# Four-layer conditioned transformer: adaptive layernorm, sixteen-head attention and MLP

A Trainium2 kernel in raw Bass, and a series of changes to it. Each change is traced through the code, then its result is given.

The kernel runs four transformer layers on two batches of 512 tokens, with adaptive layernorm, softmax attention over sixteen heads of width 9, and an MLP. A host-side plan lists steps such as mod, gates, stack, xhat, spread, qk, max, exp, copy, shuffle, norm, proj and w2, and every engine walks that one list in order, issuing only its own share of each step. Matmuls write the PSUM rings `ringA` (two slots) and `ringB` (three slots) and the single-bank accumulator `ctxP`, which the scalar engine copies into `ctxS` for the vector engine to normalise. Work on different engines is ordered by counting semaphores, such as `a_ready` and `a_free` for the rings, and loads carry semaphores that step by 16. Scratch is reused: `ctxS` and `sums` first serve the modulation sums, and the second slots of `w_qk` and `w_1` first hold the gate weights.

## The inputs

The reference program's inputs, by name, type and shape:

~~~text
x: float32 [2, 512, 144]
cond_1152: float32 [2, 144]
L0_cond_Wq: float32 [144, 144]
L0_cond_Wk: float32 [144, 144]
L0_cond_Wv: float32 [144, 144]
L0_cond_Wp: float32 [144, 144]
L0_cond_bp: float32 [144]
L0_cond_W1: float32 [144, 576]
L0_cond_b1: float32 [576]
L0_cond_W2: float32 [576, 144]
L0_cond_b2: float32 [144]
L0_cond_Wa: float32 [144, 864]
L0_cond_ba: float32 [864]
L1_cond_w_qkv: float32 [144, 432]
L1_cond_b_qkv: float32 [432]
L1_cond_w_proj: float32 [144, 144]
L1_cond_b_proj: float32 [144]
L1_cond_w_fc1: float32 [144, 576]
L1_cond_b_fc1: float32 [576]
L1_cond_w_fc2: float32 [576, 144]
L1_cond_b_fc2: float32 [144]
L1_cond_w_ada: float32 [144, 864]
L1_cond_b_ada: float32 [864]
L2_cond_W_qkv: float32 [144, 432]
L2_cond_b_qkv: float32 [432]
L2_cond_W_proj: float32 [144, 144]
L2_cond_b_proj: float32 [144]
L2_cond_W_fc1: float32 [144, 576]
L2_cond_b_fc1: float32 [576]
L2_cond_W_fc2: float32 [576, 144]
L2_cond_b_fc2: float32 [144]
L2_cond_W_ada: float32 [144, 864]
L2_cond_b_ada: float32 [864]
L3_cond_ln1_w: float32 [144]
L3_cond_ln1_b: float32 [144]
L3_cond_wq: float32 [144, 144]
L3_cond_wk: float32 [144, 144]
L3_cond_wv: float32 [144, 144]
L3_cond_wo: float32 [144, 144]
L3_cond_wo_b: float32 [144]
L3_cond_ln2_w: float32 [144]
L3_cond_ln2_b: float32 [144]
L3_cond_fc1_w: float32 [144, 576]
L3_cond_fc1_b: float32 [576]
L3_cond_fc2_w: float32 [576, 144]
L3_cond_fc2_b: float32 [144]
L3_cond_ada_w: float32 [144, 864]
L3_cond_ada_b: float32 [864]
~~~

## The kernel

This version passes the check below. Parts that the changes do not touch are left out, as marked.

~~~python
from contextlib import ExitStack
import concourse.bass as bass
from concourse import mybir
F32 = mybir.dt.float32
F32R = mybir.dt.float32r
BF16 = mybir.dt.bfloat16
ACT = mybir.ActivationFunctionType
ALU = mybir.AluOpType
AX_X = mybir.AxisListType.X
P = 128
LAYERS = 4
B, T, D = 2, 512, 144
HEADS = 16
HD = D // HEADS
HID = 4 * D
TT = T // P
QUAD = 4
GROUPS = HEADS // QUAD
DREM = D - P
REM = 3 * DREM + 2
SROWS = 3 * HD
MROW = SROWS
PADD = 32
SUM = 2 * HD
HT = -(-HID // P)
HLAST = HID - (HT - 1) * P
AT = {"copy": 1, "recip0": 2, "recip1": 2, "norm0": 3, "proj0": 4, "recip2": 3, "recip3": 4, "norm1": 5, "proj1": 6,
      "xhat": 8, "spread": 9, "w1": 10, "w20": 13, "w21": 14, "next_xhat": 16, "entry": 17, "stack": 29}
ENTRY = (1, 2, 3, 4, 8, 9, 10, 11, 6, 7)
GG0 = (0, 7, 8, 9, 11, 10, 13)
MOD, GATES, STACK1 = (6, 10, 14), (8, 12, 16, 20), 30
FIRST_LEAD = 10
SHIFT_AFTER = 1
PACE = (1, 0, 1, 0, 1, 0, 1, 1, 0, 1, 2, 2, 1, 2, 2, 1, 1, 1, 1, 1, 1, 1, 1, 1, 1, 1, 1, 1, 1, 1, 1, 1)
FIRST_PACE = (1, 1, 1, 2) + (1,) * 28
UNITS = [(l, b, g) for l in range(LAYERS) for b in range(B) for g in range(GROUPS)]
QUARTERS = TT * len(UNITS)
EPS = (1e-6, 1e-6, 1e-6, 1e-5)
MLP_FUNC = (ACT.Silu, ACT.Gelu_apprx_tanh, ACT.Gelu_apprx_tanh, ACT.Gelu)
NEG = -1e30
MODS = 4
NC = 8 + MODS * B
NR = 2 * GROUPS * P + D + HID
SCALE = HD ** -0.5
class Step:
    def __init__(self, kind, a, bj, n, l=0, b=0, half=0, side=0, gg=0, p=0, u=0, t=0, e=None, m=None):
        self.kind, self.a, self.bj, self.n = kind, a, bj, n
        self.l, self.b, self.half = l, b, half
        self.side, self.gg, self.p = side, gg, p
        self.u, self.t, self.e, self.m = u, t, e, m
def make_plan():
# ... lines 52 to 54 left out
    exps_last = set()
    def add(kind, a=0, bb=0, **k):
        plan.append(Step(kind, jobs["a"], jobs["b"], made.get(kind, 0), **k))
        jobs["a"] += a
        jobs["b"] += bb
        made[kind] = made.get(kind, 0) + 1
        if kind == "split":
            side = "split_k" if k["side"] else "split_q"
            made[side] = made.get(side, 0) + 1
    def chain(l, b):
        at = {}
        def put(key, kind, **k):
            at.setdefault(AT[key], []).append((kind, k))
        put("copy", "copy", b=b, gg=1)
        put("copy", "shuffle", gg=1)
        for p in range(TT):
            put(f"recip{p}", "recip", p=p)
            if p % 2:
                put(f"norm{p // 2}", "norm", l=l, b=b, gg=1, p=p // 2)
                put(f"proj{p // 2}", "proj", a=1, l=l, b=b, p=p // 2)
        put("xhat", "xhat", l=l, b=b, half=1)
        put("spread", "spread", bb=2, l=l, b=b, half=1)
        for m in range(HT):
            at.setdefault(AT["w1"] + m // 3, []).append(("w1", dict(bb=1, l=l, b=b, p=m)))
        exps_last.add(8 * GROUPS * (B * l + b + 1) + AT["w1"] + 1)
        for p in range(2):
            put(f"w2{p}", "w2", a=1, l=l, b=b, p=p)
        if l + 1 < LAYERS:
            put("next_xhat", "xhat", l=l + 1, b=b, half=0)
            for k, v in entry(l + 1, b).items():
                at.setdefault(AT["entry"] + k, []).extend(v)
        if b == B - 1 and l + 2 < LAYERS:
            put("stack", "stack", l=l + 2)
        return at
    def entry(l, b):
        at = {0: [("spread", dict(bb=2, l=l, b=b, half=0))]}
        for i, side in enumerate((0, 1) * GROUPS):
            at.setdefault(ENTRY[i], []).append(("qk", dict(bb=1, l=l, b=b, side=side, gg=i // 2)))
            at.setdefault(ENTRY[i] + 1, []).append(("split", dict(b=b, side=side, gg=i // 2)))
        for p in range(2):
            at.setdefault(ENTRY[8 + p], []).append(("v", dict(bb=1, l=l, b=b, p=p)))
        return at
    def place(first, pieces):
        for h, steps in pieces.items():
            dense.setdefault(first + h, []).extend(steps)
    dense = {}
    add("stats", b=0)
    add("mod", l=0)
    add("xhat", l=0, b=0, half=0)
    add("stack", l=0)
    first = entry(0, 0)
    for h in sorted(first):
        if h <= ENTRY[3] + 1:
            for kind, k in first[h]:
                add(kind, **k)
        else:
            dense.setdefault(h - ENTRY[3] - 10, []).extend(first[h])
    for l in range(1, LAYERS):
        dense.setdefault(MOD[l - 1], []).append(("mod", dict(l=l)))
    for l in range(LAYERS):
        dense.setdefault(GATES[l], []).append(("gates", dict(a=1, l=l)))
    place(-3, {0: [("stats", dict(b=1))]})
    place(1, {0: [("xhat", dict(l=0, b=1, half=0))]})
    place(STACK1, {0: [("stack", dict(l=1))]})
    place(2, entry(0, 1))
    for l in range(LAYERS):
        for b in range(B):
            own = 8 * GROUPS * (B * l + b)
            place(own + 17, {0: [("copy", dict(b=b, gg=0))]})
            place(own + 17, {GG0[0]: [("shuffle", dict(gg=0))]})
            for p in range(TT):
# ... lines 126 to 160 left out
def span(l, tile):
    return P * tile if l == 0 else 0
def program(nc, A, out):
    plan = make_plan()
    ctx = ExitStack()
    with ctx:
        def sb(name, shape, dt=F32):
            return ctx.enter_context(nc.sbuf_tensor(name, shape, dt))
        def sem(name):
            return ctx.enter_context(nc.semaphore(name))
        X = sb("X", [P, B * TT, D])
# ... lines 172 to 186 left out
        mod = sb("mod", [P, LAYERS, MODS, B])
        modr = sb("modr", [REM, LAYERS, MODS, B])
        lnw = sb("lnw", [P, 4])
        lnwr = sb("lnwr", [REM, 4])
        gate = sb("gate", [P, LAYERS, 2, B, D])
        consts = sb("consts", [P, NC])
        spare = sb("spare", [P, LAYERS])
        ident = sb("ident", [P, P])
        identb = sb("identb", [P, P], BF16)
        maskS = sb("maskS", [P, P], BF16)
        maskT = sb("maskT", [P, P], BF16)
        half = sb("half", [P, TT])
        Qs = sb("Qs", [P, B, GROUPS, T], F32R)
        Ks = sb("Ks", [P, B, GROUPS, T], F32R)
        Qz = sb("Qz", [P, 2, QUAD, T], F32R)
        Kz = sb("Kz", [P, 2, QUAD, T], F32R)
        V = sb("V", [P, B, TT, HEADS, PADD])
        probs = sb("probs", [P, 2 * QUAD, T])
        NM = MODS * (D + 1)
# ... lines 206 to 222 left out
        XE = 180
# ... lines 224 to 232 left out
        gates_w = [w_1[:, 1, 0:2 * D]] + [
            w_qk[:, 1, :, :, :].rearrange("p a b c -> p (a b c)")[:, i * 2 * D:(i + 1) * 2 * D] for i in range(3)]
        ringA = ctx.enter_context(nc.psum_tensor("ringA", [P, 2, 2, T], F32))
        ringB = ctx.enter_context(nc.psum_tensor("ringB", [P, 3, T], F32))
        ctxP = ctx.enter_context(nc.psum_tensor("ctxP", [P, T], F32))
        small_in = sem("small_in")
        x_in = sem("x_in")
        w_in = [sem(f"w_in{l}") for l in range(LAYERS)]
        raw_in = sem("raw_in")
        c_in = sem("c_in")
        ada_in = [sem(f"ada_in{l}") for l in range(LAYERS)]
        gate_in = sem("gate_in")
        prod_ok = sem("prod_ok")
        ones_ok = sem("ones_ok")
        prod_used = sem("prod_used")
        cleared = sem("cleared")
        consts_ok = sem("consts_ok")
        pool_ops = sem("pool_ops")
        dve_ops = sem("dve_ops")
        silu_c = sem("silu_c")
        silu_b = sem("silu_b")
        mod_ok = sem("mod_ok")
        w_rounded = sem("w_rounded")
        w_ok = sem("w_ok")
        a_ready, a_free = sem("a_ready"), sem("a_free")
        b_ready, b_free = sem("b_ready"), sem("b_free")
# ... lines 259 to 298 left out
        block = ctx.enter_context(nc.Block())
        def load(eng, semaphore, dst, src, counter, i=0):
            eng.dma_start(dst, src).then_inc(semaphore, 16)
            counter[i] += 16
        def load_qkr(eng, l):
            if l >= 2:
                eng.wait_ge(b_ready, qk_done[l - 2, B - 1])
            if l > 0:
                eng.wait_ge(w_ok, l)
            load(eng, raw_in, raw_r[:, :], A["w_r"][l], n_raw)
            load(eng, w_in[l], w_qk[:, l % 2, :, :, :].rearrange("p s g c -> p (s g c)"), A["w_qk"][l], n_w, l)
        def load_w1(eng, l):
            if l >= 2:
                eng.wait_ge(b_ready, w1_done[l - 2, B - 1])
            load(eng, w_in[l], w_1[:, l % 2, :], A["w_1"][l], n_w, l)
        def load_rest(eng, l):
            load(eng, w_in[l], w_v[:, l, :], A["w_v"][l], n_w, l)
            load(eng, w_in[l], w_p[:, l, :, :], A["w_p"][l], n_w, l)
            load(eng, w_in[l], w_2[:, l, :, :], A["w_2"][l], n_w, l)
        def load_ada(eng, l):
            load(eng, ada_in[l], adaT[:, l, :], A["adaT_main"][l], n_ada, l)
            load(eng, ada_in[l], adaT3[l], A["adaT_rem"][l], n_ada, l)
        @block.sync
        def _(sp):
            x_v = A["x"].rearrange("b (t p) d -> p (b t) d", p=P)
            load_ada(sp, 0)
            sp.dma_start(X[:, :, :], x_v).then_inc(x_in, 16)
            load_qkr(sp, 0)
            for l in range(1, LAYERS):
                load_ada(sp, l)
            for l in range(LAYERS):
                load(sp, gate_in, gates_w[l], A["ada_main"][l], n_gate)
            load(sp, gate_in, adar, A["ada_rem"], n_gate)
            load_rest(sp, 0)
            load_w1(sp, 0)
            def apart(what, u):
                l, b, g = UNITS[u]
                src, dst, sems, side = (Qs, Qz, qz_in, 0) if what == "q" else (Ks, Kz, kz_in, 1)
                sp.wait_ge(qk_ok, qk_job[l, b, side, g].n + 1)
                if u < 2:
                    sp.wait_ge(apart_zero, 1)
                elif what == "q":
                    sp.wait_ge(a_ready, scores_before[4 * (u - 2) + 3])
                else:
                    sp.wait_ge(b_ready, exps_before[4 * (u - 2) + 3])
                for j in range(QUAD):
                    rows = slice(PADD * j, PADD * (j + 1))
                    sp.dma_start(dst[rows, u % 2, j, :].bitcast(F32),
                                 src[rows, b, g, :].bitcast(F32)).then_inc(sems[u % 2], 16)
            requested = projected = stacked = 0
            moved = {"q": 0, "k": 0}
            split, used = {"q": 0, "k": 0}, {"q": 0, "k": 0}
            for s in plan:
# ... lines 352 to 361 left out
                if s.kind == "gates" and s.l == LAYERS - 1:
                    sp.wait_ge(a_ready, gates_done)
                    load_qkr(sp, 1)
                    load_w1(sp, 1)
                    requested = 2
                    for l in range(1, LAYERS):
                        sp.wait_ge(mod_ok, l + 1)
                        load_rest(sp, l)
                projected += s.kind == "qk" and s.b == B - 1 and s.gg == GROUPS - 1 and s.side == 1
# ... lines 371 to 378 left out
            for i in range(2 * B):
                tiles = slice(i * half_batch, (i + 1) * half_batch)
                sp.wait_ge(x_done, i + 1)
                sp.dma_start(out_v[:, tiles, :], X[:, tiles, :]).then_inc(stored, 16)
            sp.wait_ge(stored, 2 * B * 16)
        @block.scalar
        def _(act):
            load(act, c_in, cB[:, :, :], A["c"].rearrange("b (a d) -> a b d", a=1).broadcast_to([P, B, D]), n_c)
            load(act, c_in, cT[:, :], A["c_main"], n_c)
            load(act, c_in, cR[:, :], A["c_rem"], n_c)
            load(act, small_in, consts[:, :], A["consts"], n_small)
            load(act, small_in, lnw[:, :], A["ln_main"], n_small)
            load(act, small_in, lnwr[:, :], A["ln_rem"], n_small)
            load(act, small_in, modr[3 * DREM:REM, :, :, :].rearrange("p a b c -> p (a b c)"),
                 A["modones"], n_small)
            act.wait_ge(c_in, n_c[0])
            nc.scalar.activation(sB[:, :, 0:D], cB[:, :, :], ACT.Silu).then_inc(silu_c, 1)
            nc.scalar.activation(sT[:, :], cT[:, :], ACT.Silu).then_inc(silu_c, 1)
            nc.scalar.activation(sR[:, :], cR[:, :], ACT.Silu).then_inc(silu_c, 1)
            for s in plan:
                if s.kind == "exp" and s.e is not None:
                    l, b, g = UNITS[s.e // TT]
                    kt = s.e % TT
                    q0 = span(l, kt)
                    base = min(q0, T - 2 * P)
                    for i in range(2):
                        job = s.bj + i
                        j = 2 * s.p + i
                        act.wait_ge(b_ready, job + 1)
                        if s.e < 2 and j == 0:
                            act.wait_ge(mod_ok, 1)
                        if s.e >= 2:
                            act.wait_ge(pv_done, s.e - 1)
                        nc.scalar.activation(probs[:, QUAD * (s.e % 2) + j, q0:T],
                                             ringB[:, job % 3, q0 - base:T - base],
                                             ACT.Exp, scale=SCALE).then_inc(b_free, 1)
                elif s.kind == "spread":
                    v0 = 2 * s.half
                    act.wait_ge(mod_ok, s.l + 1)
                    act.wait_ge(b_ready, s.bj + 1)
                    if s.n >= 1:
                        act.wait_ge(hrem_ok, s.n)
                    for to in (yrem, hrnd):
                        last = nc.scalar.activation(to[:, :], ringB[0:REM, s.bj % 3, :], ACT.Identity,
                                                    scale=modr[:, s.l, v0 + 1, s.b:s.b + 1],
                                                    bias=modr[:, s.l, v0, s.b:s.b + 1])
                    last.then_inc(b_free, 1)
                    act.wait_ge(b_ready, s.bj + 2)
                    nc.scalar.activation(hmain[:, :], ringB[:, (s.bj + 1) % 3, :], ACT.Identity,
                                         scale=mod[:, s.l, v0 + 1, s.b:s.b + 1],
                                         bias=mod[:, s.l, v0, s.b:s.b + 1]).then_inc(b_free, 1)
                elif s.kind == "stack":
                    act.wait_ge(raw_in, 16 * (s.l + 1))
                    if s.l >= 2:
                        act.wait_ge(b_ready, w1_done[s.l - 2, B - 1])
                    nc.scalar.activation(w_r[:, s.l % 2, :], raw_r[:, :], ACT.Copy).then_inc(w_rounded, 1)
                elif s.kind == "qk":
                    act.wait_ge(b_ready, s.bj + 1)
                    if s.n >= 2:
                        act.wait_ge(qk_ok, s.n - 1)
                    nc.scalar.activation(part[:, s.n % 2, :], ringB[:, s.bj % 3, :], ACT.Copy)
                    nc.scalar.activation(full[:, s.n % 2, :], ringB[:, s.bj % 3, :], ACT.Copy).then_inc(b_free, 1)
                elif s.kind == "copy":
                    act.wait_ge(pv_done, 8 * (s.n + 1))
                    if s.n:
                        act.wait_ge(norm_ok, 2 * s.n)
                    if s.n == 0:
                        act.wait_ge(mod_ok, LAYERS)
                    nc.scalar.activation(ctxS[:, :], ctxP[:, :], ACT.Copy).then_inc(ctx_free, 1)
                elif s.kind == "xhat":
                    act.wait_ge(nmr_ok, s.n + 1)
                    if s.n >= 1:
                        act.wait_ge(b_ready, ln_steps[s.n - 1].bj + 2)
                    for tt in range(TT):
                        last = nc.scalar.activation(xe[:, tt, 0:P], X[:, s.b * TT + tt, 0:P], ACT.Identity,
                                                    scale=rstd[:, tt:tt + 1], bias=nmr[:, tt:tt + 1])
                    last.then_inc(xmain_ok, 1)
                elif s.kind == "v":
                    act.wait_ge(b_ready, s.bj + 1)
                    if s.n == 0:
                        act.wait_ge(cleared, 1)
                    for k in range(2):
                        tt = 2 * s.p + k
# ... lines 462 to 469 left out
                elif s.kind == "w1":
                    rows = P if s.p < HT - 1 else HLAST
                    act.wait_ge(b_ready, s.bj + 1)
                    if s.n == 0:
                        act.wait_ge(ones_ok, 1)
                    nc.scalar.activation(hid[0:rows, s.p, :], ringB[0:rows, s.bj % 3, :],
                                         MLP_FUNC[s.l]).then_inc(b_free, 1)
        @block.gpsimd
        def _(pool):
            done = [0]
            def then(ins):
                done[0] += 1
                return ins.then_inc(pool_ops, 1)
            def settled():
                pool.wait_ge(pool_ops, done[0])
            then(nc.gpsimd.memset(half[:, :], -0.5))
            then(nc.gpsimd.memset(xe[:, :, D + 2 * DREM:XE], 0.0))
            for m in (ident, identb, maskS, maskT):
                then(nc.gpsimd.memset(m[:, :], 0.0))
            settled()
            for m in (ident, identb):
                then(nc.gpsimd.affine_select(out=m[:, :], in_=m[:, :], compare_op=ALU.not_equal, fill=1.0,
                                             base=0, pattern=[[-1, P]], channel_multiplier=1))
            then(nc.gpsimd.affine_select(out=maskS[:, :], in_=maskS[:, :], compare_op=ALU.is_ge, fill=NEG,
                                         base=0, pattern=[[-1, P]], channel_multiplier=1))
            then(nc.gpsimd.affine_select(out=maskT[:, :], in_=maskT[:, :], compare_op=ALU.is_ge, fill=NEG,
                                         base=0, pattern=[[1, P]], channel_multiplier=-1))
            settled()
            nc.gpsimd.memset(sB[:, :, D:D + 1], 1.0).then_inc(consts_ok, 1)
            pool.wait_ge(consts_ok, 1)
            def products(l):
                pool.wait_ge(ada_in[l], n_ada[l])
                for b in range(B):
                    if l:
                        pool.wait_ge(prod_used, B * (l - 1) + b + 1)
                    s_b = sB[:, b, :].rearrange("p (a k) -> p a k", a=1).broadcast_to([P, MODS, D + 1])
                    nc.gpsimd.tensor_tensor(prods[b].rearrange("p (v k) -> p v k", v=MODS),
                                            adaT[:, l, :].rearrange("p (v k) -> p v k", v=MODS), s_b,
                                            ALU.mult).then_inc(prod_ok, 1)
            def power(s):
                pool.wait_ge(stats_ok, s.n + 1)
                if s.n >= 1:
                    pool.wait_ge(xhat_ok, s.n)
                    pool.wait_ge(xmain_ok, s.n)
                nc.gpsimd.tensor_tensor(rstd[:, :], ve[:, :], half[:, :], ALU.pow).then_inc(rstd_ok, 1)
            pool.wait_ge(silu_c, 3)
            products(0)
            power(plan_xhat[0])
            then(nc.gpsimd.memset(V[:, :, :, :, HD:PADD], 0.0))
            then(nc.gpsimd.memset(V[:, :, :, :, 0:HD], 0.0))
            settled()
            for b in range(B):
                for sx in range(2):
                    v = V[:, b, :, :, SUM + sx:SUM + sx + 1].rearrange("p t (g s j) c -> p s (t g) (j c)", g=2, s=2)
                    then(nc.gpsimd.memset(v[:, sx], 1.0))
            settled()
            nc.gpsimd.memset(mrow[:, :, :], 0.0).then_inc(cleared, 1)
            then(nc.gpsimd.memset(Qz[:, :, :, :].bitcast(F32), 0.0))
            nc.gpsimd.memset(Kz[:, :, :, :].bitcast(F32), 0.0).then_inc(apart_zero, 1)
            for s in plan:
                if s.kind == "xhat" and s.n >= 1:
                    power(s)
                elif s.kind == "mod" and s.l >= 1:
                    products(s.l)
                    if s.l == LAYERS - 1:
                        pool.wait_ge(prod_ok, B * LAYERS)
                        nc.gpsimd.memset(hid[HLAST:HLAST + 1, HT - 1, :], 1.0).then_inc(ones_ok, 1)
                        pool.wait_ge(ones_ok, 1)
        @block.vector
        def _(dve):
            done = [0]
            def then(ins):
                done[0] += 1
                return ins.then_inc(dve_ops, 1)
            def settled():
                dve.wait_ge(dve_ops, done[0])
            dve.wait_ge(silu_c, 3)
            dve.wait_ge(consts_ok, 1)
            dve.wait_ge(small_in, n_small[0])
            then(nc.vector.tensor_scalar(sR[:, :], sR[:, :], consts[:, 4:5], consts[:, 5:6], ALU.mult, ALU.add))
            settled()
            then(nc.vector.tensor_copy(sTb[:, :, :], sT[:, :].rearrange("p (b a) -> p b a", a=1).broadcast_to([P, B, P])))
            nc.vector.tensor_copy(sRb[:, :, :], sR[:, :].rearrange("p (b a) -> p b a", a=1).broadcast_to(
                [P, B, P])).then_inc(silu_b, 1)
            def modulation(s):
                dve.wait_ge(ada_in[s.l], n_ada[s.l])
                for b in range(B):
                    for i, buf in enumerate((ctxS, sums)):
                        n = 2 * (D + 1)
                        s_b = sB[0:3 * DREM, b, :].rearrange("p (a k) -> p a k", a=1).broadcast_to(
                            [3 * DREM, 2, D + 1])
                        then(nc.vector.tensor_tensor(
                            buf[0:3 * DREM, 0:n].rearrange("p (v k) -> p v k", v=2),
                            adaT3[s.l][:, i * n:(i + 1) * n].rearrange("p (v k) -> p v k", v=2), s_b, ALU.mult))
                        shares[i] = done[0]
                    for i, buf in enumerate((ctxS, sums)):
                        dve.wait_ge(dve_ops, shares[i])
                        then(nc.vector.tensor_reduce(
                            modr[0:3 * DREM, s.l, 2 * i:2 * i + 2, b],
                            buf[0:3 * DREM, 0:n].rearrange("p (v k) -> p v k", v=2), AX_X, ALU.add))
                    dve.wait_ge(prod_ok, B * s.l + b + 1)
                    nc.vector.tensor_reduce(
                        mod[:, s.l, :, b], prods[b].rearrange("p (v k) -> p v k", v=MODS),
                        AX_X, ALU.add).then_inc(prod_used, 1)
                    settled()
                dve.wait_ge(prod_used, B * (s.l + 1))
                plus = consts[:, 8:8 + MODS * B]
                for rows, dst in ((P, mod), (3 * DREM, modr)):
                    cols = dst[0:rows, s.l, :, :].rearrange("p v b -> p (v b)")
                    then(nc.vector.tensor_tensor(cols, cols, plus[0:rows, :], ALU.add))
                settled()
                if s.l == LAYERS - 1:
                    for dst, wb in ((mod, lnw), (modr[0:3 * DREM], lnwr[0:3 * DREM])):
                        for h in range(2):
                            sh, sc = dst[:, s.l, 2 * h, :], dst[:, s.l, 2 * h + 1, :]
                            then(nc.vector.scalar_tensor_tensor(out=sh, in0=sc, scalar=wb[:, 2 * h:2 * h + 1],
                                                                in1=sh, op0=ALU.mult, op1=ALU.add))
                            settled()
                            then(nc.vector.tensor_scalar(sc, sc, wb[:, 2 * h + 1:2 * h + 2], None, ALU.mult))
                    settled()
                nc.vector.memset(spare[:, s.l:s.l + 1], 0.0).then_inc(mod_ok, 1)
            def statistics(b, tiles):
                for tt in tiles:
                    then(nc.vector.bn_stats(st[:, tt, :], X[:, b * TT + tt, :]))
            def aggregate(tiles):
                for tt in tiles:
                    then(nc.vector.bn_aggr(mv[:, tt, :], st[:, tt, :]))
            def variances(l):
                nc.vector.tensor_scalar(ve[:, :], mv[:, :, 1], EPS[l], None, ALU.add).then_inc(stats_ok, 1)
            def normalise(s):
                dve.wait_ge(rstd_ok, s.n + 1)
                if s.n >= 1:
                    dve.wait_ge(xmain_ok, s.n)
                nc.vector.scalar_tensor_tensor(out=nmr[:, :], in0=mv[:, :, 0], scalar=-1.0, in1=rstd[:, :],
                                               op0=ALU.mult, op1=ALU.mult).then_inc(nmr_ok, 1)
                if s.n >= 1:
                    dve.wait_ge(b_ready, ln_steps[s.n - 1].bj + 2)
# ... lines 607 to 614 left out
            def residual(s, h):
# ... lines 616 to 623 left out
                nc.vector.tensor_tensor(part_, ringA[:, s.a % 2, 0, 0:2 * D].rearrange("p (a d) -> p a d", d=D), g,
                                        ALU.mult).then_inc(a_free, 1)
                if s.p == 1 and not last_use:
                    dve.wait_ge(dve_ops, added[0])
# ... lines 628 to 632 left out
                if last_use:
                    add.then_inc(x_done, 1)
                    return
                then(add)
# ... lines 637 to 647 left out
            added = [0]
            shuffled = [0]
            inverted = [0]
            norms = 0
            for s in plan:
                if s.kind == "stats":
                    dve.wait_ge(x_in, 16)
                    if s.n > 0:
                        dve.wait_ge(xhat_ok, s.n)
                    statistics(s.b, range(TT))
                    settled()
                    aggregate(range(TT))
                    settled()
                    variances(0)
                elif s.kind == "mod":
                    modulation(s)
                elif s.kind == "gates":
                    dve.wait_ge(a_ready, s.a + 1)
                    to = gate[:, s.l, :, :, :].rearrange("p h b d -> p (h b d)")
                    then(nc.vector.tensor_copy(to[:, 0:3 * D], ringA[:, s.a % 2, 0, 0:3 * D]))
                    nc.vector.tensor_copy(to[:, 3 * D:4 * D], ringA[:, s.a % 2, 1, 0:D]).then_inc(a_free, 1)
                    settled()
                elif s.kind == "stack":
                    dve.wait_ge(w_rounded, s.l + 1)
                    nc.vector.scalar_tensor_tensor(out=w_r[:, s.l % 2, :], in0=w_r[:, s.l % 2, :].bitcast(F32),
                                                   scalar=consts[0:REM, 3:4], in1=raw_r[:, :],
                                                   op0=ALU.mult, op1=ALU.add).then_inc(w_ok, 1)
                elif s.kind == "max":
                    l, b, g = UNITS[s.m // TT]
                    qt = s.m % TT
# ... lines 678 to 695 left out
                elif s.kind == "shift":
                    l, b, g = UNITS[s.u]
                    dve.wait_ge(a_ready, s.a + 1)
                    nc.vector.tensor_tensor(Qs[:, b, g, :], ringA[:, s.a % 2, 0, :], Qs[:, b, g, :].bitcast(F32),
                                            ALU.add).then_inc(a_free, 1)
                elif s.kind == "xhat":
                    normalise(s)
                elif s.kind == "spread":
                    dve.wait_ge(b_free, s.bj + 1)
                    nc.vector.scalar_tensor_tensor(out=hrem[:, :], in0=hrnd[:, :].bitcast(F32),
                                                   scalar=consts[0:REM, 2:3], in1=yrem[:, :],
                                                   op0=ALU.mult, op1=ALU.add).then_inc(hrem_ok, 1)
                elif s.kind == "split":
                    dve.wait_ge(b_free, qk_steps[s.n].bj + 1)
                    dst = (Ks if s.side else Qs)[:, s.b, s.gg, :]
                    nc.vector.scalar_tensor_tensor(out=dst, in0=part[:, s.n % 2, :].bitcast(F32),
                                                   scalar=consts[:, s.side:s.side + 1],
                                                   in1=full[:, s.n % 2, :], op0=ALU.mult,
                                                   op1=ALU.add).then_inc(qk_ok, 1)
                elif s.kind == "shuffle":
                    dve.wait_ge(ctx_free, s.n + 1)
                    if norms:
                        dve.wait_ge(norm_ok, norms)
                    mask = [SUM + 1 if HD <= i < 2 * HD or i == SUM + 1 else SUM for i in range(PADD)]
                    nc.vector.stream_shuffle(sums[:, :], ctxS[:, :], mask).then_inc(sums_ok, 1)
                    shuffled[0] = s.n + 1
                elif s.kind == "recip":
                    cols = slice(s.p * P, (s.p + 1) * P)
                    dve.wait_ge(sums_ok, shuffled[0])
                    then(nc.vector.reciprocal(sums[:, cols], sums[:, cols]))
                    inverted[0] = done[0]
                elif s.kind == "norm":
                    cols = slice(s.p * 2 * P, (s.p + 1) * 2 * P)
                    dve.wait_ge(dve_ops, inverted[0])
                    nc.vector.tensor_tensor(ctxN[:, s.gg, cols], ctxS[:, cols], sums[:, cols],
                                            ALU.mult).then_inc(norm_ok, 1)
                    norms += 1
                elif s.kind == "proj":
                    residual(s, 0)
                elif s.kind == "w2":
                    residual(s, 1)
        @block.tensor
        def _(pe):
            def mm(out_, lhsT, rhs, start, stop):
                return nc.tensor.matmul(out_, lhsT, rhs, start=start, stop=stop)
            def claim_a(job):
                if job >= 2:
                    pe.wait_ge(a_free, job - 1)
            def claim_b(job):
                if job >= 3:
                    pe.wait_ge(b_free, job - 2)
            C_V = 2 * GROUPS * P
            C_1 = C_V + D
            def weights(s):
                pe.wait_ge(w_ok, s.l + 1)
                pe.wait_ge(w_in[s.l], n_w[s.l])
            pe.wait_ge(silu_b, 1)
            pe.wait_ge(silu_c, 3)
            for s in plan:
                if s.kind == "gates":
                    claim_a(s.a)
                    pe.wait_ge(gate_in, n_gate[0])
                    rows = slice(PADD * s.l, PADD * s.l + DREM + 1)
                    for h in range(2):
                        for b in range(B):
                            k, at = divmod(h * B + b, 3)
                            o = ringA[:, s.a % 2, k, at * D:(at + 1) * D]
                            mm(o, sTb[:, b, :], gates_w[s.l][:, h * D:(h + 1) * D], True, False)
                            last = mm(o, sRb[rows, b, :], adar[rows, h * D:(h + 1) * D], False, True)
                    last.then_inc(a_ready, 1)
                elif s.kind == "shift":
                    claim_a(s.a)
                    pe.wait_ge(mrow_ok, s.u + 1)
                    for qt in range(TT):
                        last = mm(ringA[:, s.a % 2, 0, qt * P:(qt + 1) * P], mrow[:, qt, :], identb[:, :], True, True)
                    last.then_inc(a_ready, 1)
                elif s.kind == "exp":
                    def score_t(i):
# ... lines 774 to 781 left out
                        if kt == 0 and j == 0:
                            pe.wait_ge(a_free, shift_job[unit] + 1)
                            pe.wait_ge(kz_in[unit % 2], 16 * QUAD * (unit // 2 + 1))
                        last = mm(ringB[:, job % 3, 0:T - base], Kz[:, unit % 2, j, kt * P:(kt + 1) * P],
                                  Qs[:, b, g, base:T], True, l > 0)
# ... lines 787 to 790 left out
                    def weigh():
# ... lines 792 to 794 left out
                        q0 = span(l, kt)
                        pe.wait_ge(b_free, exps_before[e])
                        if kt == 0 and g == 0:
                            pe.wait_ge(b_free, v_done[l, b])
                        if kt == 0 and g % 2 == 0 and e >= 8:
                            pe.wait_ge(ctx_free, e // 8)
                        for j in range(QUAD):
                            last = mm(ctxP[PADD * j:PADD * (j + 1), q0:T], V[:, b, kt, QUAD * g + j, :],
                                      probs[:, QUAD * (e % 2) + j, q0:T], g % 2 == 0 and kt == 0,
                                      g % 2 == 1 and kt == TT - 1)
                        last.then_inc(pv_done, 1)
                    if s.e is not None:
                        score_t(0)
# ... lines 808 to 811 left out
                elif s.kind == "max":
# ... lines 813 to 817 left out
                    if qt == 0 and s.p == 0:
                        pe.wait_ge(qk_ok, qk_job[l, b, 1, g].n + 1)
                        pe.wait_ge(qz_in[unit % 2], 16 * QUAD * (unit // 2 + 1))
                    for i in range(2):
                        j = 2 * s.p + i
# ... lines 823 to 828 left out
                elif s.kind == "proj":
                    claim_a(s.a)
                    weights(s)
                    pe.wait_ge(norm_ok, norm_done[s.l, s.b, s.p])
                    for k in range(2):
                        tt = 2 * s.p + k
# ... lines 835 to 838 left out
                elif s.kind == "spread":
                    if s.n == 0:
                        pe.wait_ge(consts_ok, 1)
                    pe.wait_ge(xhat_ok, s.n + 1)
                    for i, (c0, rows) in enumerate(((P, REM), (0, P))):
                        claim_b(s.bj + i)
                        if i:
                            pe.wait_ge(xmain_ok, s.n + 1)
                        for tt in range(TT):
                            last = nc.tensor.transpose(ringB[0:rows, (s.bj + i) % 3, tt * P:(tt + 1) * P],
                                                       xe[:, tt, c0:c0 + rows], ident[:, :])
                        last.then_inc(b_ready, 1)
                elif s.kind == "qk":
                    claim_b(s.bj)
                    weights(s)
                    ln = ln_job[s.l, s.b, 0]
                    pe.wait_ge(b_free, ln.bj + 2)
                    pe.wait_ge(hrem_ok, ln.n + 1)
                    mm(ringB[:, s.bj % 3, :], w_qk[:, s.l % 2, s.side, s.gg, :], hmain[:, :], True, False)
                    at = (GROUPS * s.side + s.gg) * P
# ... lines 859 to 867 left out
                elif s.kind == "w1":
                    ln = ln_job[s.l, s.b, 1]
                    weights(s)
                    pe.wait_ge(b_free, ln.bj + 2)
                    pe.wait_ge(hrem_ok, ln.n + 1)
                    m = s.p
                    rows = P if m < HT - 1 else HLAST
# ... lines 875 to 879 left out
                elif s.kind == "w2":
                    claim_a(s.a)
                    pe.wait_ge(ones_ok, 1)
                    pe.wait_ge(b_free, w1_done[s.l, s.b])
                    for i in range(2):
                        tt = 2 * s.p + i
# ... lines 886 to 891 left out
def kernel(**inputs):
# ... lines 893 to 895 left out
    I = {name: np.asarray(a) for name, a in inputs.items()}
# ... lines 897 to 908 left out
    def stack(w):
        s = np.zeros((w.shape[0], HEADS, PADD), w.dtype)
        s[:, :, 0:SROWS] = np.tile(w.reshape(-1, HEADS, HD), (1, 1, 3))
        return s.reshape(-1, HEADS * PADD)
# ... lines 913 to 959 left out
    for name, a in {"x": I["x"], "c_main": I["cond_1152"].T[0:P], "c_rem": c_rem, "ln_main": ln[0:P],
# ... lines 961 to 966 left out
        args[name] = nc.dram_tensor(f"in_{name}", a.shape, mybir.dt.from_np(a.dtype), kind="ExternalInput").ap()
    out = nc.dram_tensor("out_x", (B, T, D), F32, kind="ExternalOutput").ap()
# ... lines 969 to 971 left out
~~~

## The check

Each version is built for the chip and then run in the instruction-level simulator with its race detector on. The run must end, and the outputs must be finite and agree with the reference within bounds. A version can fail by a data race (a PSUM bank conflict among them), a semaphore race, a deadlock, NaN or inf, wrong values, a read of memory that it has not written, or a refusal by the build. The simulator fills memory that was never written with NaN and refuses most reads of bytes that still belong to an earlier tile.

## Change 1, to the kernel above

~~~diff
--- before.py
+++ after.py
@@ -27,8 +27,8 @@
 AT = {"copy": 1, "recip0": 2, "recip1": 2, "norm0": 3, "proj0": 4, "recip2": 3, "recip3": 4, "norm1": 5, "proj1": 6,
       "xhat": 8, "spread": 9, "w1": 10, "w20": 13, "w21": 14, "next_xhat": 16, "entry": 17, "stack": 29}
 ENTRY = (1, 2, 3, 4, 8, 9, 10, 11, 6, 7)
-GG0 = (0, 7, 8, 9, 11, 10, 13)
-MOD, GATES, STACK1 = (6, 10, 14), (8, 12, 16, 20), 30
+GG0 = (6, 7, 8, 9, 11, 10, 13)
+MOD, GATES = (1, 3, 5), (2, 4, 6, 8)
 FIRST_LEAD = 10
 SHIFT_AFTER = 1
 PACE = (1, 0, 1, 0, 1, 0, 1, 1, 0, 1, 2, 2, 1, 2, 2, 1, 1, 1, 1, 1, 1, 1, 1, 1, 1, 1, 1, 1, 1, 1, 1, 1)
@@ -100,8 +100,8 @@
     dense = {}
     add("stats", b=0)
     add("mod", l=0)
+    add("stack", l=0)
     add("xhat", l=0, b=0, half=0)
-    add("stack", l=0)
     first = entry(0, 0)
     for h in sorted(first):
         if h <= ENTRY[3] + 1:
@@ -110,12 +110,11 @@
         else:
             dense.setdefault(h - ENTRY[3] - 10, []).extend(first[h])
     for l in range(1, LAYERS):
-        dense.setdefault(MOD[l - 1], []).append(("mod", dict(l=l)))
+        dense.setdefault(MOD[l - 1] - FIRST_LEAD, []).append(("mod", dict(l=l)))
     for l in range(LAYERS):
-        dense.setdefault(GATES[l], []).append(("gates", dict(a=1, l=l)))
+        dense.setdefault(GATES[l] - FIRST_LEAD, []).append(("gates", dict(a=1, l=l)))
     place(-3, {0: [("stats", dict(b=1))]})
-    place(1, {0: [("xhat", dict(l=0, b=1, half=0))]})
-    place(STACK1, {0: [("stack", dict(l=1))]})
+    place(1, {0: [("xhat", dict(l=0, b=1, half=0)), ("stack", dict(l=1))]})
     place(2, entry(0, 1))
     for l in range(LAYERS):
         for b in range(B):
~~~

This change plans the later mod steps and all gates steps before the main stream, swaps the first stack and xhat, brings layer 1's stack forward, and delays the GG0 shuffle. Two things are to be checked: whether every semaphore the moved steps wait on is raised by work not queued behind them, and whether ctxS and sums keep their values from each write to its last read.

A mod step waits in `modulation` for `ada_in[l]`, loaded ahead of the sync engine's plan loop, and for `dve.wait_ge(prod_ok, B * s.l + b + 1)`. `products(l)` raises that count on gpsimd in the same step; its own wait, `prod_used` at `B * (l - 1) + b + 1`, belongs to the previous layer's mod. The mods sit at keys -9, -7, -5 and the gates at -8, -6, -4, -2. A gates step needs `gate_in`, loaded before the loop, `silu_b` from the vector prologue, and `a_free` of the job two back. Layer 1's stack, now at key 1, waits for `raw_in` at 32; sync issues that load at the last gates step, key -2, behind `w_ok` at 1 from stack 0. Stack 0 needs the first `raw_in` load and, on the vector engine, the `w_rounded` that the scalar engine raises in the same step. Every wait points to earlier work.

`ctxS` and `sums` are scratch until the fourth mod. The first copy has `act.wait_ge(mod_ok, LAYERS)`, so it overwrites `ctxS` after all four. Each later copy waits for `norm_ok` at `2 * s.n`, and each later shuffle for `norms`. Moving the shuffle from offset 0 to 6 keeps it ahead of every other `GG0` entry, the least being 7.

Verdict: it passes the check.

Result: the version passed the check.

## Change 2, on top of change 1

~~~diff
--- before.py
+++ after.py
@@ -189,7 +189,7 @@
         lnwr = sb("lnwr", [REM, 4])
         gate = sb("gate", [P, LAYERS, 2, B, D])
         consts = sb("consts", [P, NC])
-        spare = sb("spare", [P, LAYERS])
+        spare = sb("spare", [P, LAYERS + 1])
         ident = sb("ident", [P, P])
         identb = sb("identb", [P, P], BF16)
         maskS = sb("maskS", [P, P], BF16)
@@ -235,7 +235,7 @@
         ringB = ctx.enter_context(nc.psum_tensor("ringB", [P, 3, T], F32))
         ctxP = ctx.enter_context(nc.psum_tensor("ctxP", [P, T], F32))
         small_in = sem("small_in")
-        x_in = sem("x_in")
+        x_in = [sem(f"x_in{b}") for b in range(B)]
         w_in = [sem(f"w_in{l}") for l in range(LAYERS)]
         raw_in = sem("raw_in")
         c_in = sem("c_in")
@@ -248,6 +248,7 @@
         consts_ok = sem("consts_ok")
         pool_ops = sem("pool_ops")
         dve_ops = sem("dve_ops")
+        half_ok = sem("half_ok")
         silu_c = sem("silu_c")
         silu_b = sem("silu_b")
         mod_ok = sem("mod_ok")
@@ -320,9 +321,10 @@
         @block.sync
         def _(sp):
             x_v = A["x"].rearrange("b (t p) d -> p (b t) d", p=P)
+            sp.dma_start(X[:, 0:TT, :], x_v[:, 0:TT, :]).then_inc(x_in[0], 16)
             load_ada(sp, 0)
-            sp.dma_start(X[:, :, :], x_v).then_inc(x_in, 16)
             load_qkr(sp, 0)
+            sp.dma_start(X[:, TT:B * TT, :], x_v[:, TT:B * TT, :]).then_inc(x_in[1], 16)
             for l in range(1, LAYERS):
                 load_ada(sp, l)
             for l in range(LAYERS):
@@ -383,15 +385,18 @@
         @block.scalar
         def _(act):
             load(act, c_in, cB[:, :, :], A["c"].rearrange("b (a d) -> a b d", a=1).broadcast_to([P, B, D]), n_c)
-            load(act, c_in, cT[:, :], A["c_main"], n_c)
-            load(act, c_in, cR[:, :], A["c_rem"], n_c)
+            load(act, small_in, cT[:, :], A["c_main"], n_small)
+            load(act, small_in, cR[:, :], A["c_rem"], n_small)
             load(act, small_in, consts[:, :], A["consts"], n_small)
             load(act, small_in, lnw[:, :], A["ln_main"], n_small)
             load(act, small_in, lnwr[:, :], A["ln_rem"], n_small)
             load(act, small_in, modr[3 * DREM:REM, :, :, :].rearrange("p a b c -> p (a b c)"),
                  A["modones"], n_small)
+            act.wait_ge(half_ok, 1)
+            nc.scalar.activation(spare[:, LAYERS:LAYERS + 1], half[:, 0:1], ACT.Silu)
             act.wait_ge(c_in, n_c[0])
             nc.scalar.activation(sB[:, :, 0:D], cB[:, :, :], ACT.Silu).then_inc(silu_c, 1)
+            act.wait_ge(small_in, n_small[0])
             nc.scalar.activation(sT[:, :], cT[:, :], ACT.Silu).then_inc(silu_c, 1)
             nc.scalar.activation(sR[:, :], cR[:, :], ACT.Silu).then_inc(silu_c, 1)
             for s in plan:
@@ -481,7 +486,7 @@
                 return ins.then_inc(pool_ops, 1)
             def settled():
                 pool.wait_ge(pool_ops, done[0])
-            then(nc.gpsimd.memset(half[:, :], -0.5))
+            nc.gpsimd.memset(half[:, :], -0.5).then_inc(half_ok, 1)
             then(nc.gpsimd.memset(xe[:, :, D + 2 * DREM:XE], 0.0))
             for m in (ident, identb, maskS, maskT):
                 then(nc.gpsimd.memset(m[:, :], 0.0))
@@ -511,7 +516,7 @@
                     pool.wait_ge(xhat_ok, s.n)
                     pool.wait_ge(xmain_ok, s.n)
                 nc.gpsimd.tensor_tensor(rstd[:, :], ve[:, :], half[:, :], ALU.pow).then_inc(rstd_ok, 1)
-            pool.wait_ge(silu_c, 3)
+            pool.wait_ge(silu_c, 1)
             products(0)
             power(plan_xhat[0])
             then(nc.gpsimd.memset(V[:, :, :, :, HD:PADD], 0.0))
@@ -542,16 +547,23 @@
                 return ins.then_inc(dve_ops, 1)
             def settled():
                 dve.wait_ge(dve_ops, done[0])
-            dve.wait_ge(silu_c, 3)
-            dve.wait_ge(consts_ok, 1)
-            dve.wait_ge(small_in, n_small[0])
-            then(nc.vector.tensor_scalar(sR[:, :], sR[:, :], consts[:, 4:5], consts[:, 5:6], ALU.mult, ALU.add))
-            settled()
-            then(nc.vector.tensor_copy(sTb[:, :, :], sT[:, :].rearrange("p (b a) -> p b a", a=1).broadcast_to([P, B, P])))
-            nc.vector.tensor_copy(sRb[:, :, :], sR[:, :].rearrange("p (b a) -> p b a", a=1).broadcast_to(
-                [P, B, P])).then_inc(silu_b, 1)
+            def spread_silu():
+                dve.wait_ge(silu_c, 3)
+                then(nc.vector.tensor_scalar(sR[:, :], sR[:, :], consts[:, 4:5], consts[:, 5:6],
+                                             ALU.mult, ALU.add))
+                settled()
+                for dst, src in ((sTb, sT), (sRb, sR)):
+                    cols = src[:, :].rearrange("p (b a) -> p b a", a=1).broadcast_to([P, B, P])
+                    if dst is sTb:
+                        then(nc.vector.tensor_copy(dst[:, :, :], cols))
+                    else:
+                        nc.vector.tensor_copy(dst[:, :, :], cols).then_inc(silu_b, 1)
             def modulation(s):
                 dve.wait_ge(ada_in[s.l], n_ada[s.l])
+                if s.l == 0:
+                    dve.wait_ge(silu_c, 1)
+                    dve.wait_ge(consts_ok, 1)
+                    dve.wait_ge(small_in, n_small[0])
                 for b in range(B):
                     for i, buf in enumerate((ctxS, sums)):
                         n = 2 * (D + 1)
@@ -650,7 +662,7 @@
             norms = 0
             for s in plan:
                 if s.kind == "stats":
-                    dve.wait_ge(x_in, 16)
+                    dve.wait_ge(x_in[s.b], 16)
                     if s.n > 0:
                         dve.wait_ge(xhat_ok, s.n)
                     statistics(s.b, range(TT))
@@ -667,6 +679,8 @@
                     nc.vector.tensor_copy(to[:, 3 * D:4 * D], ringA[:, s.a % 2, 1, 0:D]).then_inc(a_free, 1)
                     settled()
                 elif s.kind == "stack":
+                    if s.l == 0:
+                        spread_silu()
                     dve.wait_ge(w_rounded, s.l + 1)
                     nc.vector.scalar_tensor_tensor(out=w_r[:, s.l % 2, :], in0=w_r[:, s.l % 2, :].bitcast(F32),
                                                    scalar=consts[0:REM, 3:4], in1=raw_r[:, :],
@@ -748,12 +762,11 @@
             def weights(s):
                 pe.wait_ge(w_ok, s.l + 1)
                 pe.wait_ge(w_in[s.l], n_w[s.l])
-            pe.wait_ge(silu_b, 1)
-            pe.wait_ge(silu_c, 3)
             for s in plan:
                 if s.kind == "gates":
                     claim_a(s.a)
                     pe.wait_ge(gate_in, n_gate[0])
+                    pe.wait_ge(silu_b, 1)
                     rows = slice(PADD * s.l, PADD * s.l + DREM + 1)
                     for h in range(2):
                         for b in range(B):
~~~

This change splits the X load per batch, moves cT and cR to small_in, warms up Silu, and defers the sR, sTb and sRb work into spread_silu. Two things are to be checked: whether the memset of half is ordered before power reads it without its pool_ops count, and whether sTb and sRb are complete before the gates matmuls without a circular wait.

The memset of `half` now raises `half_ok`. On the scalar queue `act.wait_ge(half_ok, 1)` stands ahead of the `sB` activation, whose completion takes `silu_c` to 1. Gpsimd passes `pool.wait_ge(silu_c, 1)` before `power(plan_xhat[0])`, so its `ALU.pow` reads `half` after the memset by way of `half_ok` and `silu_c`. `done[0]` and `pool_ops` each lose one count, so the `settled()` waits still match.

`spread_silu` runs in layer 0's stack step, third in the plan, and waits for `silu_c` at 3. The scalar engine reaches 3 ahead of its plan loop, after 16 on `c_in` and 96 on `small_in` from six loads; none of these needs the vector engine. `settled()` closes the scaling of `sR`, then `sTb` and `sRb` are copied, and the second copy raises `silu_b`. These two copies, their order and the increment on the second are those of the kernel above, which passes with them, and the Trainium skill's page "PSUM — Partial Sum Buffer" calls the vector queue strict FIFO, so that count covers `sTb` as before.

The gates matmuls stand behind `pe.wait_ge(silu_b, 1)`, and all gates steps are planned after stack 0, so no circle forms.

Verdict: it passes the check.

Result: the version passed the check.

## Change 3, to the kernel above

~~~diff
--- before.py
+++ after.py
@@ -713,7 +713,7 @@
                                                    in1=full[:, s.n % 2, :], op0=ALU.mult,
                                                    op1=ALU.add).then_inc(qk_ok, 1)
                 elif s.kind == "shuffle":
-                    dve.wait_ge(ctx_free, s.n + 1)
+                    dve.wait_ge(pv_done, 8 * (s.n + 1))
                     if norms:
                         dve.wait_ge(norm_ok, norms)
                     mask = [SUM + 1 if HD <= i < 2 * HD or i == SUM + 1 else SUM for i in range(PADD)]
~~~

This change makes the shuffle step wait on pv_done instead of ctx_free before stream_shuffle reads ctxS. Two things are to be checked: whether the scalar engine's copy into ctxS is complete when stream_shuffle reads it, and whether the norm step's later read of ctxS is still ordered after that copy.

The matmuls of `weigh` raise `pv_done` once per key tile, so a pair of head groups gives 2 x 4 = 8. The copy step waits for `act.wait_ge(pv_done, 8 * (s.n + 1))`, then writes `ctxS` from `ctxP` and raises `ctx_free` on completion. The shuffle step now has `dve.wait_ge(pv_done, 8 * (s.n + 1))`, the same count. With `s.n` at 0 the eighth increment releases both engines, since the copy's further wait, `mod_ok` at `LAYERS`, is met by mod steps planned earlier. `norms` is still 0, so the second wait is skipped, and `stream_shuffle` can read all 512 columns of `ctxS` while the scalar engine is writing them. The read and the write have no order, and the sums can be taken from what that buffer held before the copy.

The norm step waits for `dve.wait_ge(dve_ops, inverted[0])`, a count from recip; recip waits for `sums_ok`, which the shuffle raises. All of that is vector work, and the shuffle's `ctx_free` wait was what tied the chain to the copy. The norm's read of `ctxS` loses that tie as well, but it is queued behind the shuffle, so the shuffle's read is the first to race.

Verdict: it fails with a data race.

Result: the version failed with a data race.

~~~text
RaceCondition: Single-core race (core 0)
READ(ctxS) without proper synchronization with prior op WRITE(ctxS) which is Activation instruction #126, but this READ is only synchronized with Activation instructions through #122.
Prior Instruction I-736 : ACT Activation wait:S[mod_ok]>=4 out=[dt.float32@ctxS_set:[[512, 128], [1, 512]]] in=[dt.float32@ctxP_set:[[512, 128], [1, 512]], 0, 1, 0] func=ActivationFunctionType.Copy  update:S[ctx_free]++1
Current Instruction I-3191 : DVE StreamShuffle wait:S[pv_done]>=8 out=[dt.float32@sums_set:[[512, 128], [1, 512]]] in=[dt.float32@ctxS_set:[[512, 128], [1, 512]]] mask=(18, 18, 18, 18, 18, 18, 18, 18, 18, 19, 19, 19, 19, 19, 19, 19, 19, 19, 18, 19, 18, 18, 18, 18, 18, 18, 18, 18, 18, 18, 18, 18)  update:S[sums_ok]++1
~~~

## Change 4, on top of change 2

~~~diff
--- before.py
+++ after.py
@@ -24,11 +24,13 @@
 SUM = 2 * HD
 HT = -(-HID // P)
 HLAST = HID - (HT - 1) * P
-AT = {"copy": 1, "recip0": 2, "recip1": 2, "norm0": 3, "proj0": 4, "recip2": 3, "recip3": 4, "norm1": 5, "proj1": 6,
+AT_MOST = {"copy": 1, "recip0": 2, "recip1": 2, "norm0": 3, "proj0": 4, "recip2": 3, "recip3": 4, "norm1": 5, "proj1": 6,
       "xhat": 8, "spread": 9, "w1": 10, "w20": 13, "w21": 14, "next_xhat": 16, "entry": 17, "stack": 29}
+AT_LAST = {"copy": 1, "recip0": 2, "recip1": 2, "norm0": 2, "recip2": 3, "recip3": 3, "norm1": 3, "proj0": 4, "proj1": 4,
+           "xhat": 5, "spread": 6, "w1": 7, "w20": 9, "w21": 9}
 ENTRY = (1, 2, 3, 4, 8, 9, 10, 11, 6, 7)
-GG0 = (6, 7, 8, 9, 11, 10, 13)
-MOD, GATES = (1, 3, 5), (2, 4, 6, 8)
+GG0 = (0, 7, 8, 9, 11, 10, 13)
+MOD, GATES, STACK1 = (6, 10, 14), (8, 12, 16, 20), 30
 FIRST_LEAD = 10
 SHIFT_AFTER = 1
 PACE = (1, 0, 1, 0, 1, 0, 1, 1, 0, 1, 2, 2, 1, 2, 2, 1, 1, 1, 1, 1, 1, 1, 1, 1, 1, 1, 1, 1, 1, 1, 1, 1)
@@ -63,6 +65,7 @@
             made[side] = made.get(side, 0) + 1
     def chain(l, b):
         at = {}
+        AT = AT_LAST if (l, b) == (LAYERS - 1, B - 1) else AT_MOST
         def put(key, kind, **k):
             at.setdefault(AT[key], []).append((kind, k))
         put("copy", "copy", b=b, gg=1)
@@ -100,8 +103,8 @@
     dense = {}
     add("stats", b=0)
     add("mod", l=0)
+    add("xhat", l=0, b=0, half=0)
     add("stack", l=0)
-    add("xhat", l=0, b=0, half=0)
     first = entry(0, 0)
     for h in sorted(first):
         if h <= ENTRY[3] + 1:
@@ -110,11 +113,12 @@
         else:
             dense.setdefault(h - ENTRY[3] - 10, []).extend(first[h])
     for l in range(1, LAYERS):
-        dense.setdefault(MOD[l - 1] - FIRST_LEAD, []).append(("mod", dict(l=l)))
+        dense.setdefault(MOD[l - 1], []).append(("mod", dict(l=l)))
     for l in range(LAYERS):
-        dense.setdefault(GATES[l] - FIRST_LEAD, []).append(("gates", dict(a=1, l=l)))
+        dense.setdefault(GATES[l], []).append(("gates", dict(a=1, l=l)))
     place(-3, {0: [("stats", dict(b=1))]})
-    place(1, {0: [("xhat", dict(l=0, b=1, half=0)), ("stack", dict(l=1))]})
+    place(1, {0: [("xhat", dict(l=0, b=1, half=0))]})
+    place(STACK1, {0: [("stack", dict(l=1))]})
     place(2, entry(0, 1))
     for l in range(LAYERS):
         for b in range(B):
~~~

This change restores the kernel's earlier placement of mod, gates, stack and xhat, and gives the last chain a tighter table, AT_LAST. Two things are to be checked: whether AT_LAST keeps every step of the last chain behind its producers with no circular wait, and whether spread_silu, called from layer 0's stack step, raises silu_b before the gates steps need it without blocking the vector queue.

In `AT_LAST` copy and shuffle keep key 1. Key 2 holds recip0, recip1, norm0 in the order in which `chain` appends them, key 3 holds recip2, recip3, norm1, and key 4 holds proj0, proj1. Xhat is at 5 and spread at 6. `HT` is 5, so `AT["w1"] + m // 3` gives 7 for three w1 steps and 8 for two; both w2 steps are at 9. The last chain has `l + 1 < LAYERS` and `l + 2 < LAYERS` false, so the keys missing from the table are never looked up. Norm waits on `inverted[0]` after its two recips, proj on `norm_ok`, spread on `xhat_ok` and `xmain_ok`, and w2 on `w1_done`. Each wait names an earlier step, and proj0 with proj1 needs two `ringA` slots, which exist.

The first four planned steps are stats, mod, xhat and stack of layer 0. There `spread_silu` waits for `silu_c` at 3, which the scalar engine raises before its plan loop from `half_ok`, `c_in` and `small_in`, without the vector engine. `silu_b` rises once. The first gates step, at key 8, meets `pe.wait_ge(silu_b, 1)` behind it.

Verdict: it passes the check.

Result: the version passed the check.

## Change 5, to the kernel above

~~~diff
--- before.py
+++ after.py
@@ -717,7 +717,7 @@
                     if norms:
                         dve.wait_ge(norm_ok, norms)
                     mask = [SUM + 1 if HD <= i < 2 * HD or i == SUM + 1 else SUM for i in range(PADD)]
-                    nc.vector.stream_shuffle(sums[:, :], ctxS[:, :], mask).then_inc(sums_ok, 1)
+                    nc.vector.stream_shuffle(sums[:, :], ctxP[:, :], mask).then_inc(sums_ok, 1)
                     shuffled[0] = s.n + 1
                 elif s.kind == "recip":
                     cols = slice(s.p * P, (s.p + 1) * P)
~~~

This change makes stream_shuffle read the softmax sums from ctxP in PSUM instead of from the copy in ctxS. Two things are to be checked: whether ctxP stays unwritten by the next matmuls of weigh until stream_shuffle has read it, and whether the scalar engine's copy out of ctxP is finished before stream_shuffle accesses the same bank.

`ctxP` is `[P, T]` in fp32, 512 x 4 = 2048 bytes per partition, which is one PSUM bank. The shuffle step waits for `dve.wait_ge(ctx_free, s.n + 1)` and now reads that bank on all partitions. The line by which `weigh` reclaims the bank is `pe.wait_ge(ctx_free, e // 8)`, taken when `kt == 0`, `g % 2 == 0` and `e >= 8`. At `e` = 8 it asks for 1, and the shuffle with `s.n` = 0 also asks for 1. The scalar engine's copy raises that one count and so releases both engines. The shuffle reports its own end through `sums_ok`, which recip awaits on the vector queue. The matmul with its start flag set can therefore write partitions 0 to 31 of `ctxP` while `stream_shuffle` still reads them.

The copy out of `ctxP` raises `ctx_free` when it completes, so the shuffle starts after it. The next copy waits for `norm_ok` at `2 * s.n`, past the shuffle, so those two engines never meet in the bank.

The tensor write and the vector read can meet. PSUM does not arbitrate between two engines in one bank and quadrant, so the sums can come back corrupted.

Verdict: it fails with a data race.

Result: the version failed with a data race.

~~~text
PsumBankConflict: PSUM bank conflict (core 0): PE WRITE(ctxP) and the earlier DVE READ(ctxP) both use PSUM bank 7, partitions 0-31, and nothing orders them: the earlier instruction is DVE instruction #155 and engine PE is only synchronized with DVE instructions through #153. Two engines may not access one 2048-byte PSUM bank within the same 32-partition quadrant at the same time, reads included and whether or not their bytes overlap (here partitions 0-127 on DVE and 0-31 on PE): the bank is one single-ported RAM per partition and the hardware does not arbitrate. On trn2 the NEFF runs to completion and NRT reports TRAINIUM_NC_ERROR_TYPE_PSUM_COLLISION (NRT_EXEC_COMPLETED_WITH_ERR, code 1004), a colliding read can return corrupted data and a colliding Activation or DVE write is mostly dropped; measured for every pairing of a PE write, an Activation read or write and a DVE read or write in one block, clean across quadrants and across banks. Order the two with a semaphore wait, or put them on different banks. (neuron-cc's scheduler fences such pairs, in a pass concourse does not run; Tile serializes the accesses to each PSUM bank.)
[cut]
~~~

## Change 6, on top of change 2

~~~diff
--- before.py
+++ after.py
@@ -24,11 +24,13 @@
 SUM = 2 * HD
 HT = -(-HID // P)
 HLAST = HID - (HT - 1) * P
-AT = {"copy": 1, "recip0": 2, "recip1": 2, "norm0": 3, "proj0": 4, "recip2": 3, "recip3": 4, "norm1": 5, "proj1": 6,
+AT_MOST = {"copy": 1, "recip0": 2, "recip1": 2, "norm0": 3, "proj0": 4, "recip2": 3, "recip3": 4, "norm1": 5, "proj1": 6,
       "xhat": 8, "spread": 9, "w1": 10, "w20": 13, "w21": 14, "next_xhat": 16, "entry": 17, "stack": 29}
+AT_LAST = {"copy": 1, "recip0": 2, "recip1": 2, "norm0": 2, "recip2": 3, "recip3": 3, "norm1": 3, "proj0": 4, "proj1": 4,
+           "xhat": 5, "spread": 6, "w1": 7, "w20": 9, "w21": 9}
 ENTRY = (1, 2, 3, 4, 8, 9, 10, 11, 6, 7)
-GG0 = (6, 7, 8, 9, 11, 10, 13)
-MOD, GATES = (1, 3, 5), (2, 4, 6, 8)
+GG0 = (0, 7, 8, 9, 11, 10, 13)
+MOD, GATES, STACK1 = (6, 10, 14), (8, 12, 16, 20), 30
 FIRST_LEAD = 10
 SHIFT_AFTER = 1
 PACE = (1, 0, 1, 0, 1, 0, 1, 1, 0, 1, 2, 2, 1, 2, 2, 1, 1, 1, 1, 1, 1, 1, 1, 1, 1, 1, 1, 1, 1, 1, 1, 1)
@@ -63,6 +65,7 @@
             made[side] = made.get(side, 0) + 1
     def chain(l, b):
         at = {}
+        AT = AT_LAST if (l, b) == (LAYERS - 1, B - 1) else AT_MOST
         def put(key, kind, **k):
             at.setdefault(AT[key], []).append((kind, k))
         put("copy", "copy", b=b, gg=1)
@@ -100,8 +103,8 @@
     dense = {}
     add("stats", b=0)
     add("mod", l=0)
+    add("xhat", l=0, b=0, half=0)
     add("stack", l=0)
-    add("xhat", l=0, b=0, half=0)
     first = entry(0, 0)
     for h in sorted(first):
         if h <= ENTRY[3] + 1:
@@ -110,11 +113,12 @@
         else:
             dense.setdefault(h - ENTRY[3] - 10, []).extend(first[h])
     for l in range(1, LAYERS):
-        dense.setdefault(MOD[l - 1] - FIRST_LEAD, []).append(("mod", dict(l=l)))
+        dense.setdefault(MOD[l - 1], []).append(("mod", dict(l=l)))
     for l in range(LAYERS):
-        dense.setdefault(GATES[l] - FIRST_LEAD, []).append(("gates", dict(a=1, l=l)))
+        dense.setdefault(GATES[l], []).append(("gates", dict(a=1, l=l)))
     place(-3, {0: [("stats", dict(b=1))]})
-    place(1, {0: [("xhat", dict(l=0, b=1, half=0)), ("stack", dict(l=1))]})
+    place(1, {0: [("xhat", dict(l=0, b=1, half=0))]})
+    place(STACK1, {0: [("stack", dict(l=1))]})
     place(2, entry(0, 1))
     for l in range(LAYERS):
         for b in range(B):
@@ -235,7 +239,7 @@
         ringB = ctx.enter_context(nc.psum_tensor("ringB", [P, 3, T], F32))
         ctxP = ctx.enter_context(nc.psum_tensor("ctxP", [P, T], F32))
         small_in = sem("small_in")
-        x_in = [sem(f"x_in{b}") for b in range(B)]
+        x_in = sem("x_in")
         w_in = [sem(f"w_in{l}") for l in range(LAYERS)]
         raw_in = sem("raw_in")
         c_in = sem("c_in")
@@ -321,10 +325,10 @@
         @block.sync
         def _(sp):
             x_v = A["x"].rearrange("b (t p) d -> p (b t) d", p=P)
-            sp.dma_start(X[:, 0:TT, :], x_v[:, 0:TT, :]).then_inc(x_in[0], 16)
+            sp.dma_start(X[:, 0:TT, :], x_v[:, 0:TT, :]).then_inc(x_in, 16)
             load_ada(sp, 0)
             load_qkr(sp, 0)
-            sp.dma_start(X[:, TT:B * TT, :], x_v[:, TT:B * TT, :]).then_inc(x_in[1], 16)
+            sp.dma_start(X[:, TT:B * TT, :], x_v[:, TT:B * TT, :]).then_inc(x_in, 16)
             for l in range(1, LAYERS):
                 load_ada(sp, l)
             for l in range(LAYERS):
@@ -662,7 +666,7 @@
             norms = 0
             for s in plan:
                 if s.kind == "stats":
-                    dve.wait_ge(x_in[s.b], 16)
+                    dve.wait_ge(x_in, 16 * (s.n + 1))
                     if s.n > 0:
                         dve.wait_ge(xhat_ok, s.n)
                     statistics(s.b, range(TT))
@@ -672,6 +676,8 @@
                     variances(0)
                 elif s.kind == "mod":
                     modulation(s)
+                    if s.l == 1:
+                        spread_silu()
                 elif s.kind == "gates":
                     dve.wait_ge(a_ready, s.a + 1)
                     to = gate[:, s.l, :, :, :].rearrange("p h b d -> p (h b d)")
@@ -679,8 +685,6 @@
                     nc.vector.tensor_copy(to[:, 3 * D:4 * D], ringA[:, s.a % 2, 1, 0:D]).then_inc(a_free, 1)
                     settled()
                 elif s.kind == "stack":
-                    if s.l == 0:
-                        spread_silu()
                     dve.wait_ge(w_rounded, s.l + 1)
                     nc.vector.scalar_tensor_tensor(out=w_r[:, s.l % 2, :], in0=w_r[:, s.l % 2, :].bitcast(F32),
                                                    scalar=consts[0:REM, 3:4], in1=raw_r[:, :],
~~~

This change restores the earlier step placement, adds AT_LAST, puts both X loads on one semaphore x_in, and moves spread_silu from layer 0's stack to layer 1's modulation. Two things are to be checked: whether x_in reaching 16 means the first half of X has landed, and whether spread_silu raises silu_b before the gates steps need it without a circular wait.

Sync issues `X[:, 0:TT, :]` with `then_inc(x_in, 16)`, then the layer 0 loads, then `X[:, TT:B * TT, :]` with the same `then_inc(x_in, 16)`. `load_qkr(sp, 0)` skips both of its waits at `l` = 0, so both X loads can be in flight together. Each has 128 as its slowest dimension on both sides, so it runs on 16 DMA engines. The Trainium skill's page "DMA: Bandwidth & Descriptors" says each engine adds its own 1 and nothing orders the engines against one another. The first stats step waits for `16 * (s.n + 1)` = 16. Eight engines that have finished both loads give 8 x 2 = 16 while the other eight have landed nothing. The wait passes, and `bn_stats` reads tiles of batch 0 that are not there.

`spread_silu` now follows `modulation` for layer 1 at key `MOD[0]` = 6. It needs `silu_c` at 3, raised ahead of the scalar engine's plan loop. The first gates step is at key 8 behind `pe.wait_ge(silu_b, 1)`, so this place holds.

The count 16 on `x_in` has two possible sources and does not identify the first half of X.

Verdict: it fails with a semaphore race.

Result: the version failed with a semaphore race.

~~~text
SemaphoreRace: SP (I-57) increments semaphore 101:x_in from 16 to 32 and is not ordered after DVE (I-2907)'s wait for it >= 16, which can be met by SP (I-52) (incremented it to 16) and also by this update: on hardware the wait may pass after either.
~~~
